# A change to a kernel

A Trainium2 kernel in raw Bass. Each change is traced through the code before it is run; then its result is given, and at the end why.

## The inputs

The reference program's inputs, by name, type and shape:

~~~text
L0_attn_x: float32 [8, 1024, 512]
L0_attn_Wq: float32 [512, 512]
L0_attn_bq: float32 [512]
L0_attn_Wk: float32 [512, 512]
L0_attn_bk: float32 [512]
L0_attn_Wv: float32 [512, 512]
L0_attn_bv: float32 [512]
L0_attn_Wo: float32 [512, 512]
L0_attn_bo: float32 [512]
L0_ffn_fast_b: float32 [16, 16]
L0_ffn_w_fc: float32 [2048, 512]
L0_ffn_w_proj: float32 [512, 2048]
L0_ffn_u: float32 [2048, 16]
L0_ffn_v: float32 [16, 512]
L0_ffn_gate: float32 []
~~~

## The kernel

This version passes the check below. Parts that the changes do not touch are left out, as marked.

~~~python
from contextlib import ExitStack
import concourse.bass as bass
from concourse import mybir
P = 128
BATCH, SEQ, D = 8, 1024, 512
HEADS, HD = 16, 32
HIDDEN, RANK = 2048, 16
WINDOW = 256
STEP = 256
TILES = STEP // P
PER_SEQ = SEQ // STEP
NSTEP = BATCH * PER_SEQ
KD = D // P
KH = HIDDEN // P
GROUP = P // HD
NGROUP = HEADS // GROUP
NPAIR = NGROUP // 2
SLOTS = NGROUP * TILES * GROUP
NKC = WINDOW // P + 1
WIN = NKC * P
RING = 2 * STEP
ST = 3 * HD
# ... lines 23 to 28 stand in the diff
XS = 2.0 ** 11
NEG = -1e38
F32, F16, BF16, U32, F8 = mybir.dt.float32, mybir.dt.float16, mybir.dt.bfloat16, mybir.dt.uint32, mybir.dt.float8e4
ALU, ACT, AX = mybir.AluOpType, mybir.ActivationFunctionType, mybir.AxisListType
# ... lines 33 to 47 left out
QK_EARLY = ({25: (0, 0), 26: (0, 1), 27: (1, 0), 28: (1, 1), 29: (2, 0), 30: (2, 1), 62: (3, 0), 63: (3, 1)},
            {40: (0, 0), 41: (0, 1), 42: (1, 0), 43: (1, 1), 44: (2, 0), 45: (2, 1), 46: (3, 0), 47: (3, 1)})
# ... lines 50 to 56 stand in the diff
LATE_LOADS, KEY_REST, THIRD_STATS = {40: 0}, {30: 1}, {60: 2}
CONST_SLOT = {86: 0, 91: 1, 93: 2, 94: 3, 95: 4, 96: 5, 115: 6, 117: 7}
# ... lines 59 to 61 left out
def need(eng, sem, value):
    if isinstance(value, int) and value <= 0:
        return
    eng.wait_ge(sem, value)
# ... lines 66 to 80 left out
def due(it, table, slot, lag, base, early=None, late=0):
# ... lines 82 to 88 left out
def prologue(it, table, slot, lag):
    entry = table.get((it.t - BEGIN) * SLOTS + slot - lag)
    if entry is not None:
        yield entry
# ... lines 93 to 99 left out
    hg, half, r = i // (2 * GROUP), i // GROUP % 2, i % GROUP
# ... lines 101 to 116 left out
def steps(nc, A, W, out):
    with ExitStack() as ctx:
        def sb(name, shape, dt):
            return ctx.enter_context(nc.sbuf_tensor(name, shape, dt))
# ... lines 121 to 131 left out
        QK3 = W["QK3"]
# ... lines 133 to 148 left out
        x2T = sb("x2T", [P, 2, KD, STEP], F16)
# ... lines 150 to 159 left out
        x2_hop = nc.dram_tensor("x2_hop", (2, TILES, P, D), F32, kind="Internal").ap()
        qk_hop = nc.dram_tensor("qk_hop", (NGROUP, P, 4 * STEP), F16, kind="Internal").ap()
        Sb = [bank("S0"), bank("S1")]
        Tb, Ob = bank("Tb"), bank("Ob")
        Fb = [bank("F0"), bank("F1")]
        Ab, Cb = bank("Ab"), bank("Cb")
        t1w, t2w = W["t1"][:], W["t2"][:]
        t1 = t1w.bitcast(F8).rearrange("p (m k n) -> p m k n", m=KH, k=KD)
        t2 = t2w.bitcast(F8).rearrange("p (m d) -> p m d", m=KH)
# ... lines 169 to 174 stand in the diff
        f_junk = x2T[:].rearrange("p a k n -> p (a k n)")
        f_masks = [b[:].rearrange("p a n -> p (a n)").bitcast(F16).rearrange("p (h w n) -> p h w n", h=2, w=2)[:, h]
# ... lines 177 to 184 left out
        u_in, u_sc, u_r, u_part, vp, vsq, idb, idn = carve(
            x1[:].rearrange("p a i d -> p (a i d)"),
            (KH * RANK, KH * RANK, KH * RANK, 3 * KH * RANK // 2, KD * LR, KD * RANK, P // 2, P // 2))
# ... lines 188 to 191 left out
        (v_in, idh, fbT, fb6, bqk, gate, red, redA, bnd, p2, inv, vss, pow_in, pow_ex, pow_out, g23, usq, s1, s2,
         h1, h2, fac, s2c, sW) = carve(
            yb[:].rearrange("p i d -> p (i d)"), (D, P // 2, RANK, LR, 2 * KD, 1, 9, 9, 9, 9, 9, 2, 2, 2, 2, 2, KH, KH,
                                                  KD, 2 * KH, 2 * KD, KH, KD, 4))
        v_in, fbT, fb6 = v_in[0:RANK], fbT[0:RANK], fb6[0:RANK]
        idh, idf = idh.bitcast(F16), W["idf"][:]
        bqk = bqk.rearrange("p (w c) -> p w c", w=2)
        h1, h2 = h1.rearrange("p (s m) -> p s m", s=2), h2.rearrange("p (s m) -> p s m", s=2)
        x_raw = xa[:].rearrange("p i d -> p (i d)").rearrange("p (k n) -> p k n", k=KD)
        x_first = V[:, 4:8].rearrange("p (t i) d -> p t i d", t=2)
        x_bank = (Tb, Ob)
        def natural_of(t):
            return x_first[:, t] if t < 2 else xa
        def split_source(t, i):
# ... lines 206 to 212 stand in the diff
            A_full Q_free V_free qk_hi_done qk_lo_done qk_out0 qk_out1 qk_out2 qk_out3 stacked0 stacked1 stacked2 stacked3
            S_full S_done S_exp lse_done isum_done shift_cd shift_a shift_b parts_hi parts_done shift_turned shift_done
            T_full T_exp T_masked PV_done OT_hi OT_lo
            xr_in0 xr_in1 y_st y_mv y_ve y_rs y_n x1_done b_st b_mv b_ve b_rs b_xn b_turned x2_out0 x2_out1 x2_in0 x2_in1 b_xh b_xl
# ... lines 217 to 223 stand in the diff
            return x2T[:, part, :, i * P:(i + 1) * P]
        def last_block(i):
            return Sb[i][:, :].rearrange("p (k n) -> p k n", k=KD)
        def landed(i):
            return r32[:, i].rearrange("p (a k j) -> p k a j", a=GROUP, k=KD)
        def w_part(w, a, c0, c1):
            return W["w"][:, w, c0:c1, a].rearrange("p c k n -> p c (k n)")
        def w_source(w, c0, c1):
            return w_raw[w].rearrange("p (c i) -> p c i", c=KD)[:, c0:c1]
# ... lines 233 to 249 left out
        def a_wait(pe, t, pos):
            if t == 2 and pos == 0:
                pe.wait_ge(M["Q_free"], t * NGROUP)
# ... lines 253 to 262 left out
        def _(sp):
# ... lines 264 to 291 left out
            def weights():
                def load_weight(w):
                    sp.dma_start(w_raw[w], A[("Wq", "Wk", "Wv", "Wo")[w]]).then_inc(M[f"w_in{w}"], 16)
                load_natural(0)
                load_weight(0)
                for k, name in enumerate(("bq", "bk")):
                    sp.dma_start(bqk[:, k, :], A[name]).then_inc(M["small0"], 16)
# ... lines 299 to 301 left out
                sp.dma_start(W["bv"][:], A["bv"].rearrange("(a d) -> a d", a=1).to_broadcast([P, D])).then_inc(M["bv_in"], 16)
                load_natural(2)
                sp.dma_start(W["bo"][:], A["bo"].rearrange("(a d) -> a d", a=1).to_broadcast([P, D])).then_inc(M["small1"], 16)
                sp.dma_start(u_in, A["u"].rearrange("(m p) r -> p m r", p=P)).then_inc(M["small1"], 16)
                sp.dma_start(v_in, A["v"]).then_inc(M["small1"], 16)
                sp.dma_start(fbT, A["fast_b"]).then_inc(M["small1"], 16)
                sp.dma_start(gate, A["gate"].rearrange("(a b) -> a b", a=1).to_broadcast([P, 1])).then_inc(M["small1"], 16)
            def late_load():
                sp.wait_ge(M["w_lo"], 4)
                sp.dma_start(w_raw[3], A["Wo"]).then_inc(M["w_in3"], 16)
            def place_shift(t, p, hg):
                n = t * NGROUP + hg
                if n == 0:
                    sp.wait_ge(M["key_rows"], 3)
# ... lines 316 to 318 left out
                sp.dma_start(QK3[ST:ST + 2 * GROUP, hg * GROUP:(hg + 1) * GROUP, 0, :],
                             rows.to_broadcast([2 * GROUP, GROUP, STEP])).then_inc(M["shift_done"], 16)
            def stage(t, hg):
                sp.wait_ge(M["qk_hi_done"], t * NGROUP + hg + 1)
                sp.wait_ge(M["qk_lo_done"], t * NGROUP + hg + 1)
# ... lines 324 to 383 left out
            for i in range(TILES):
# ... lines 385 to 397 stand in the diff
                need(pe, M["a_xl"], t * TILES)
                for k in range(KD):
                    mm = pe.transpose(x_bank[i][:, k * P:(k + 1) * P], x_first[:, t, i, k * P:(k + 1) * P], idf)
# ... lines 401 to 410 stand in the diff
                for k in range(KD):
                    mm = pe.transpose(Sb[i][:, k * P:(k + 1) * P], yb[:, i, k * P:(k + 1) * P], idf)
                mm.then_inc(M["x2_block"], 1)
            def turn_piece(n, q):
                g = 4 * n + q
                pe.wait_ge(M["f_mask"], g + 1)
                if g == 0:
                    pe.wait_ge(M["pool_ready"], 3)
                    pe.wait_ge(M["neg_ready"], 1)
                    pe.wait_ge(M["max_read"], 3)
                need(pe, M["f_back"], g - 1)
                for j in range(KD):
                    for w, sign in enumerate((idh, idn)):
                        mm = pe.matmul(Fb[g % 2][:, j * P:(j + 1) * P], f_masks[g % 4][:, w, j * P:(j + 1) * P], sign,
                                       start=(w == 0), stop=(w == 1), skip_group_check=True)
                mm.then_inc(M["f_block"], 1)
            def turn_factors(h):
                pe.wait_ge(M["u_ready"], 1)
                if h == 0:
                    pe.wait_ge(M["pool_ready"], 4)
                    pe.wait_ge(M["max_read"], 5)
                else:
                    pe.wait_ge(M["u_back"], 1)
                for j in range(8):
                    mm = pe.transpose(Cb[:, :].bitcast(BF16)[:, j * P:(j + 1) * P], u_stack[:, 8 * h + j], idb)
                mm.then_inc(M["u_block"], 1)
            def low_rank_weights():
                pe.wait_ge(M["fb6_done"], 1)
                pe.wait_ge(M["Q_free"], 2 * NGROUP)
                pe.wait_ge(M["V_free"], 2 * TILES)
                for k in range(KD):
                    mm = pe.matmul(Cb[:, k * LR:(k + 1) * LR], v_in[:, k * P:(k + 1) * P], fb6, start=True, stop=True)
                mm.then_inc(M["vp_full"], 1)
            def output_scales():
                pe.wait_ge(M["s2_ready"], 1)
                pe.wait_ge(M["f_back"], 4 * PIECES)
                for c in range(KD):
                    mm = pe.transpose(Fb[0][:, c * P:(c + 1) * P], s2c[:, c:c + 1].to_broadcast([P, P]), idf)
                mm.then_inc(M["s2_full"], 1)
            def scores(t, p, j):
# ... lines 451 to 457 left out
                for place, c in kc:
                    if runs and (c % (RING // P)) == runs[-1][1] + runs[-1][2]:
                        runs[-1][2] += 1
                    else:
                        runs.append([place, c % (RING // P), 1])
                for place, slot, n in runs:
                    mm = pe.matmul(Sb[j % 2][:, place * P:(place + n) * P], Q3[0:ST, h, qc * P:(qc + 1) * P],
                                   K3[0:ST, h, slot * P:(slot + n) * P], start=True, stop=True,
                                   skip_group_check=True)
                mm.then_inc(M["S_full"], 1)
            def scores_transposed(t, p, i):
# ... lines 469 to 475 stand in the diff
                ring = (p - 1 + half) % (RING // STEP) * STEP
                spans = ((0, 0, 0, P), (P, P, 0, STEP)) if half == 0 else ((0, 0, 0, STEP), (P, STEP, P, P))
                for key, col, q0, width in spans:
                    mm = pe.matmul(Tb[:, col:col + width], K3[:, h, ring + key:ring + key + P],
                                   Q3[:, h, q0:q0 + width], start=True, stop=True, skip_group_check=True)
                mm.then_inc(M["T_full"], 1)
            def weighted_values(t, p, pair):
# ... lines 483 to 485 left out
                if t == 0 and pair == 0:
                    pe.wait_ge(M["max_read"], 4)
# ... lines 488 to 492 left out
                for side in range(2):
                    hg = 2 * pair + side
                    last = tile_of(p, 8 * hg + 2 * GROUP - 1)[3]
                    for k, (c, blk, q0, width, back) in enumerate(spans):
                        for r in range(GROUP):
# ... lines 498 to 500 left out
                            mm = pe.matmul(Ob[r * HD:(r + 1) * HD, side * STEP + q0:side * STEP + q0 + width],
                                           V[:, c, h * HD:(h + 1) * HD], src[:, blk * P:blk * P + width],
                                           start=(k == 0), stop=(k == len(spans) - 1), skip_group_check=True)
                mm.then_inc(M["PV_done"], 1)
            def product3(outp, a, b, low=None):
                n = 0
                for pa, pb in ((0, 0), (0, 1), (1, 0)):
                    for sem, value in low[pa, pb] if low else ():
                        pe.wait_ge(M[sem], value)
                    for k in range(KD):
                        mm = pe.matmul(outp, a(pa, k), b(pb, k), start=(n == 0), stop=(n == 3 * KD - 1),
                                       skip_group_check=True)
                        n += 1
                return mm
            def values(t, i, half):
                if half == 0:
                    if t == 0:
                        pe.wait_ge(M["w_lo"], 5)
                    a_wait(pe, t, v_pos(t, i))
                    pe.wait_ge(M["a_xl"], t * TILES + i + 1)
                cols = slice(half * D // 2, (half + 1) * D // 2)
                mm = product3(a_bank(t, v_pos(t, i))[:, cols].rearrange("p (c n) -> p c n", c=2),
                              lambda a, k: turned_of(t)[:, a, k, i * P:(i + 1) * P],
                              lambda a, k: W["w"][:, 2, 2 * half:2 * half + 2, a, k, :])
                if half == 1:
                    mm.then_inc(M["A_full"], 1)
            def queries_keys(t, hg, w):
# ... lines 528 to 535 left out
                mm = product3(a_bank(t, qk_pos(t, hg))[:, w * STEP:(w + 1) * STEP],
                              lambda a, k: W["w"][:, w, hg, a, k, :],
                              lambda a, k: turned_of(t)[:, a, k, :], low)
                if w == 1:
                    mm.then_inc(M["A_full"], 1)
            def out_projection(t, i, half):
                if half == 0:
                    if t == 0:
                        pe.wait_ge(M["w_lo"], 6)
                        pe.wait_ge(M["u_back"], 2)
                        pe.wait_ge(M["V_free"], 2 * TILES)
                        pe.wait_ge(M["Q_free"], 2 * NGROUP)
# ... lines 548 to 551 left out
                cols = slice(half * D // 2, (half + 1) * D // 2)
                mm = product3(Cb[:, cols].rearrange("p (c n) -> p c n", c=2),
                              lambda a, k: OT[:, a, k, i * P:(i + 1) * P],
                              lambda a, k: W["w"][:, 3, 2 * half:2 * half + 2, a, k, :])
                if half == 1:
                    mm.then_inc(M["C_full"], 1)
            def low_rank(t):
# ... lines 559 to 562 left out
                mm = product3(Cb[0:LR, 0:STEP], lambda a, k: W["v"][:, a, k, :], lambda a, k: x2T[:, a, k, :])
                mm.then_inc(M["C_full"], 1)
            def hidden(t, m):
# ... lines 566 to 571 left out
                for half in range(2):
                    mc = 2 * m + half
                    for k in range(KD):
                        for part in range(2):
                            pe.matmul(Fb[b][:, half * STEP:(half + 1) * STEP],
                                      t1[:, mc, k, :], x2T[:, part, k, :],
                                      start=(half == 0 and k == 0 and part == 0), stop=False,
                                      skip_group_check=True)
            def hidden_low_rank(t, m):
# ... lines 581 to 583 left out
                for half in range(2):
                    mc = 2 * m + half
                    mm = pe.matmul(Fb[b][:, half * STEP:(half + 1) * STEP], W["u"][0:LR, mc * P:(mc + 1) * P],
                                   z6[:], start=False, stop=True, skip_group_check=True)
                mm.then_inc(M[f"F_full{b}"], 1)
            def ff_out(t, i, q):
# ... lines 590 to 596 left out
                for m in range(q * KH // FF2_PIECES, (q + 1) * KH // FF2_PIECES):
                    for part in range(2):
                        mm = pe.matmul(o[:, :], r2[:, part, m, i * P:(i + 1) * P], t2[:, m, :],
                                       start=(m == 0 and part == 0), stop=(m == KH - 1 and part == 1),
                                       skip_group_check=True)
                if q == FF2_PIECES - 1:
                    mm.then_inc(M[f"F_full{i}"], 1)
            def body(it):
                for s in range(SLOTS):
                    for k in prologue(it, CONST_SLOT, s, -1):
                        if k == 0:
# ... lines 608 to 619 stand in the diff
                                turn_factors(h)
                    if it.has(0):
                        scores(it.t, it.p, s)
                    for q in range(4):
                        for n in prologue(it, PIECE_SLOT, s, 7 + q):
# ... lines 625 to 630 left out
                    for t, p, (i, half) in due(it, V_SLOT, s, 0, 2, V_EARLY):
                        values(t, i, half)
# ... lines 633 to 639 stand in the diff
                    for t, p, (i, half) in due(it, WO_SLOT, s, 0, -1):
                        out_projection(t, i, half)
# ... lines 642 to 653 left out
            weights()
            run_iterations(pe, body)
# ... lines 656 to 661 stand in the diff
                               scale=sW[:, w:w + 1]).then_inc(M["w_hi"], 1)
# ... lines 663 to 672 stand in the diff
                weight_hi(1, 0, 1)
                weight_hi(0, 1, KD)
                weight_hi(1, 1, KD)
# ... lines 676 to 678 left out
                for reg, col in ((c_score, 12), (c_q, 0), (c_k, 1)):
                    act.reg_load(reg, W["c"][0:1, col:col + 1].bitcast(U32))
# ... lines 681 to 719 left out
            def log_sums(t, hg):
# ... lines 721 to 723 left out
                act.wait_ge(M["lse_done"], t * NGROUP + hg + 1)
                act.activation(isum[:, hg % 2, :], lse[:, hg % 2, :], ACT.Exp, scale=-1.0).then_inc(M["isum_done"], 1)
            def exponentials_transposed(t, p, i):
# ... lines 727 to 731 left out
                if tile == 10:
                    act.wait_ge(M["w_lo"], 6)
# ... lines 734 to 744 left out
            def a_hi(t, i):
# ... lines 746 to 750 left out
                cols = slice(i * P, (i + 1) * P)
                act.activation(turned_of(t)[:, 0, :, cols], split_source(t, i), ACT.Copy).then_inc(M["a_xh"], 1)
# ... lines 753 to 770 left out
            def z_first(t):
                act.wait_ge(M["C_full"], (t + 1) * NC)
                act.activation(z_h[:], Cb[0:LR, 0:STEP], ACT.Copy).then_inc(M["z_hi"], 1)
# ... lines 774 to 785 left out
            def square_hi(t, m):
                act.wait_ge(M[f"F_free{m % 2}"], t * NF + m // 2 + 1)
                need(act, M["F_full1"], t * NF)
                act.activation(r2[:, 0, 2 * m:2 * m + 2, :].rearrange("p m n -> p (m n)"), r32[:, m % 2],
                               ACT.Square).then_inc(M["r2_hi"], 1)
            def body(it):
                for s in range(SLOTS):
# ... lines 793 to 818 left out
                    for w in prologue(it, WO_HI, s, 0):
                        weight_hi(w)
                    for q in range(4):
                        for n in prologue(it, PIECE_SLOT, s, q):
# ... lines 823 to 827 left out
                        if t == NSTEP - 1:
                            b_hi(t, i)
# ... lines 830 to 835 stand in the diff
                    ok, t, p, i = lagged(it, s, LAG_OT_HI)
                    if ok and i % 16 == 15:
# ... lines 838 to 845 left out
        def _(v):
            count = {}
            def then(ins, sem="dve_step"):
                count[sem] = count.get(sem, 0) + 1
                ins.then_inc(M[sem], 1)
                v.wait_ge(M[sem], count[sem])
            def leading_power(c0, c1):
                then(v.tensor_scalar(p2[:, c0:c1].bitcast(U32), bnd[:, c0:c1].bitcast(U32), 0x7F800000, None,
                                     ALU.bitwise_and))
            def inverse_powers(c0, c1, least=1e-20):
                then(v.tensor_scalar(bnd[:, c0:c1], bnd[:, c0:c1], least, None, ALU.max))
                leading_power(c0, c1)
                then(v.reciprocal(inv[:, c0:c1], p2[:, c0:c1]))
# ... lines 859 to 869 stand in the diff
                n = 2 * (c0 > 0) + w if w < 2 else 2 + w
                v.wait_ge(M["w_hi"], n + 1)
                v.scalar_tensor_tensor(w_part(w, 1, c0, c1), w_source(w, c0, c1), sW[:, w:w + 1], w_part(w, 0, c0, c1),
# ... lines 873 to 879 stand in the diff
                                       ALU.mult, ALU.mult)
                v.scalar_tensor_tensor(c[:, 12:13], p2[:, 4:5], float(HD) ** -0.5 * 2.0 ** (-2 * QK_BITS), p2[:, 5:6],
# ... lines 882 to 884 left out
                v.tensor_scalar(W["bqs"][:, 0, :], bqk[:, 0, :], inv[:, 4:5], 2.0 ** QK_BITS, ALU.mult, ALU.mult)
                then(v.tensor_scalar(W["bqs"][:, 1, :], bqk[:, 1, :], inv[:, 5:6], 2.0 ** QK_BITS, ALU.mult, ALU.mult),
                     "qk_consts")
            def value_consts():
# ... lines 889 to 935 stand in the diff
                v.wait_ge(M["pool_ready"], 5)
            def thresholds(n):
                s, h, w, c0 = (s1, h1, 4, 4 * n) if n < 4 else (s2, h2, 1, n - 4)
                mean = w / (4.0 * D)
# ... lines 940 to 942 left out
                then(v.tensor_scalar(s[:, c0:c0 + w], s[:, c0:c0 + w], mean, EPS, ALU.mult, ALU.max))
            def ternary(n, q):
                g, c0 = 4 * n + q, 4 * n + q if n < 4 else n - 4
                need(v, M["f_block"], g - 3)
                cols, h = slice(q * D, (q + 1) * D), h1 if n < 4 else h2
# ... lines 948 to 950 left out
            def ffn_consts(k):
                c = W["c"]
                if k == 0:
# ... lines 954 to 957 left out
                    v.tensor_reduce(vss[:, 0:1], vsq, AX.XY, ALU.add).then_inc(M["col_max"], 1)
                if k == 1:
                    read_columns(4, redA[:, 8:9], 0, 1, ALU.max)
                    read_columns(4, vss[:, 1:2], 1, 2, ALU.add).then_inc(M["max_read"], 1)
                    v.wait_ge(M["max_read"], 5)
                    v.tensor_tensor(pow_in[:, 0:1], redA[:, 7:8], vss[:, 1:2], ALU.mult)
                    v.scalar_tensor_tensor(g23[:, 0:1], gate, -1.0, gate, ALU.mult, ALU.max)
                    v.tensor_copy(pow_in[:, 1:2], vss[:, 1:2]).then_inc(M["pow_in_done"], 1)
# ... lines 966 to 985 left out
                if k == 7:
                    v.wait_ge(M["s2_full"], 1)
                    v.tensor_copy(W["s2"][:], Fb[0][:, :]).then_inc(M["s2_done"], 1)
# ... lines 989 to 1005 left out
            def out_lo(t, pair):
                v.wait_ge(M["OT_hi"], t * NPAIR + pair + 1)
                hi, lo = (OT[:, part, 2 * pair:2 * pair + 2, :].rearrange("p h n -> p (h n)") for part in range(2))
                v.tensor_tensor(lo, Ob[:, :], hi, ALU.subtract).then_inc(M["OT_lo"], 1)
# ... lines 1010 to 1030 left out
            def a_lo(t, i):
                v.wait_ge(M["a_xh"], t * TILES + i + 1)
                cols = slice(i * P, (i + 1) * P)
                v.tensor_tensor(turned_of(t)[:, 1, :, cols], split_source(t, i), turned_of(t)[:, 0, :, cols],
                                ALU.subtract).then_inc(M["a_xl"], 1)
            def v_evacuate(t, p, i):
# ... lines 1037 to 1040 left out
                v.scalar_tensor_tensor(V[:, p * TILES + i, :], a_bank(t, v_pos(t, i))[:, :], W["c"][:, 2:3], W["bv"][:],
                                       ALU.mult, ALU.add).then_inc(M["V_free"], 1)
            def qk_hi(t, hg):
                v.wait_ge(M["Q_free"], t * NGROUP + hg + 1)
# ... lines 1045 to 1052 left out
            def y_evacuate(t, i):
                v.wait_ge(M["C_full"], t * NC + i + 1)
                need(v, M[f"stored{i}"], (t - 1) * 16)
                v.scalar_tensor_tensor(yb[:, i], Cb[:, :], W["c"][:, 4:5], W["bo"][:], ALU.mult,
                                       ALU.add).then_inc(M["C_free"], 1)
            def y_stats(t, i):
# ... lines 1059 to 1061 left out
                v.tensor_scalar(lnve[:, 1, :], lnmv[:, 1, 1:2], EPS, None, ALU.add).then_inc(M["y_ve"], 1)
            def y_norm(t, i):
# ... lines 1064 to 1067 left out
                if t == NSTEP - 1:
# ... lines 1069 to 1071 left out
                    v.tensor_tensor(x, yb[:, i], x, ALU.add).then_inc(M["x1_done"], 1)
# ... lines 1073 to 1083 left out
            def b_turn(t, i):
# ... lines 1085 to 1087 left out
                v.transpose(sq32[:, i].rearrange("p (b k j) -> p k b j", b=GROUP, k=KD),
                            yb[:, i].rearrange("p (k b j) -> p k b j", k=KD, b=GROUP)).then_inc(M["b_turned"], 1)
# ... lines 1090 to 1095 left out
            def z_rest(t):
                v.wait_ge(M["z_hi"], t + 1)
                need(v, M["z_done"], t)
                v.scalar_tensor_tensor(z_r[:], z_h[:], W["zsel"][0:LR, 0:1], Cb[0:LR, 0:STEP], ALU.mult,
                                       ALU.add).then_inc(M["z_r1"], 1)
            def z_last(t):
                v.wait_ge(M["z_mid"], t + 1)
                need(v, M["F_full1"], t * NF - 1)
                v.scalar_tensor_tensor(z6[:], z_m[:], W["zsel"][0:LR, 1:2], z_r[:], ALU.mult,
                                       ALU.add).then_inc(M["z_done"], 1)
# ... lines 1106 to 1110 left out
            def c_evacuate(t, i):
# ... lines 1112 to 1115 left out
                v.tensor_tensor(yc[:, i, :], Fb[i][:, :], W["s2"][:], ALU.mult).then_inc(M[f"F_free{i}"], 1)
            def c_stats(t, i):
# ... lines 1118 to 1120 left out
                v.tensor_scalar(lnve[:, 3, :], lnmv[:, 3, 1:2], EPS, None, ALU.add).then_inc(M["c_ve"], 1)
            def c_norm(t, i):
# ... lines 1123 to 1126 left out
                if n == NSTEP * TILES - 1:
                    v.wait_ge(M["c_n"], n + 1)
                    v.tensor_tensor(yc[:, i, :], yc[:, i, :], x1[:, (NSTEP - 1) % 2, i, :], ALU.add).then_inc(M["c_out"], 1)
            def body(it):
                for s in range(SLOTS):
# ... lines 1132 to 1187 left out
                    for w in prologue(it, KEY_REST, s, 0):
                        weight_lo(w, 1, KD)
                    for t in prologue(it, SECOND_STATS, s, 0):
# ... lines 1191 to 1198 stand in the diff
                    for w in prologue(it, VALUE_SCALE, s, 0):
                        value_scale()
                    for t in prologue(it, SECOND_LO, s, 0):
                        for i in range(TILES):
                            a_lo(t, i)
                    for t in prologue(it, THIRD_STATS, s, 0):
                        for i in range(TILES):
                            a_stats(t, i)
                    for w in prologue(it, VALUE_LO, s, 0):
                        weight_lo(w)
                    for w in prologue(it, VALUE_CONSTS, s, 0):
# ... lines 1210 to 1226 left out
        def _(g):
# ... lines 1228 to 1235 left out
            def a_norm(t, i):
# ... lines 1237 to 1240 left out
                mean, rs = (xrows[:, i * P:(i + 1) * P, c].rearrange("p (k n) -> p k n", k=1).to_broadcast([P, KD, P])
# ... lines 1242 to 1245 left out
            def weights():
                g.memset(W["nhalf"][:], -0.5).then_inc(W["consts"], 1)
                g.memset(idf, 0.0)
                g.memset(W["mask"][:], 0.0)
# ... lines 1250 to 1255 stand in the diff
                                pattern=[[-1, P]], channel_multiplier=1).then_inc(M["pool_ready"], 1)
                g.wait_ge(M["pool_ready"], 2)
                g.tensor_copy(idh, idf).then_inc(M["pool_ready"], 1)
                g.tensor_copy(idb, idf).then_inc(M["pool_ready"], 1)
                for part in range(2):
                    last = g.affine_select(out=W["ksel"][:], in_=W["ksel"][:], compare_op=ALU.not_equal, fill=KAPPA,
                                           base=-ST - part * GROUP, pattern=[[-1, GROUP]], channel_multiplier=1)
                    last.then_inc(M["key_rows"], 1)
                    g.wait_ge(M["key_rows"], part + 1)
                g.memset(QK3[ST:P, :, 0, :], 0.0).then_inc(M["key_rows"], 1)
                g.wait_ge(M["key_rows"], 3)
# ... lines 1267 to 1272 left out
                for col, group in ((0, 3), (1, 5)):
                    zs = W["zsel"][:, col:col + 1]
# ... lines 1275 to 1280 stand in the diff
                    ins.then_inc(M["pool_step"], 1)
                    g.wait_ge(M["pool_step"], n)
                if k == 4:
                    g.wait_ge(M["fac_done"], 1)
                    step(g.tensor_tensor(u_sc, u_in, fac.rearrange("p (m o) -> p m o", o=1).to_broadcast([P, KH, RANK]),
# ... lines 1286 to 1324 left out
            def qk_lo(t, hg):
                g.wait_ge(M["qk_hi_done"], t * NGROUP + hg + 1)
                g.tensor_tensor(qkp[:, hg % 2, :, 1], qk32[:, hg % 2], qkp[:, hg % 2, :, 0],
                                ALU.subtract).then_inc(M["qk_lo_done"], 1)
            def first_residual(t, p, i):
# ... lines 1330 to 1334 left out
                g.tensor_tensor(x1[:, p % 2, i, :], yb[:, i], x1[:, p % 2, i, :], ALU.add).then_inc(M["x1_done"], 1)
# ... lines 1336 to 1339 left out
            def second_residual(t, p, i):
# ... lines 1341 to 1344 left out
                g.tensor_tensor(yc[:, i, :], yc[:, i, :], x1[:, p % 2, i, :], ALU.add).then_inc(M["c_out"], 1)
# ... lines 1346 to 1389 left out
def build(nc, A, out):
    with ExitStack() as ctx:
        def sb(name, shape, dt):
            return ctx.enter_context(nc.sbuf_tensor(name, shape, dt))
        W = {
            "w": sb("w_attn", [P, 4, KD, 2, KD, P], F16),
            "t1": sb("t1", [P, KH * KD * P // 4], F32),
            "t2": sb("t2", [P, KH * D // 4], F32),
            "u": sb("u_T", [P, HIDDEN], BF16),
            "v": sb("v_T", [P, 2, KD, LR], F16),
            "bo": sb("bo_rows", [P, D], F32), "bv": sb("bv_rows", [P, D], F32),
            "s2": sb("s2_rows", [P, D], F32),
            "mask": sb("mask", [P, WIN], F32),
            "idf": sb("idf", [P, P], F32),
            "nhalf": sb("nhalf", [P, 1], F32), "zsel": sb("zsel", [P, 2], F32),
            "c": sb("scales", [P, 14], F32), "c1": sb("c1", [P, KH], F32),
# ... lines 1406 to 1411 stand in the diff
def kernel(**inputs):
# ... lines 1413 to 1417 left out
    for name, a in inputs.items():
        short = name.replace("L0_attn_", "").replace("L0_ffn_", "")
        a = np.ascontiguousarray(a)
        if short in ("Wq", "Wk", "Wv", "Wo"):
            a = np.ascontiguousarray(a.reshape(KD, P, KD, P).transpose(3, 0, 2, 1)).reshape(P, KD * D)
# ... lines 1423 to 1439 left out
~~~

## The check

Each version is built for the chip and then run in the instruction-level simulator with its race detector on. The run must end, and the outputs must be finite and agree with the reference within bounds. A version can fail by a data race, a semaphore race, a deadlock, NaN or inf, wrong values, a read of memory that it has not written, or a refusal by the build. The simulator fills memory that was never written with NaN and refuses most reads of bytes that still belong to an earlier tile.

## Change 1, to the kernel above

~~~diff
--- before.py
+++ after.py
@@ -23,6 +23,7 @@
 HALF = GROUP * TILES // 2
 KAPPA = 2.0 ** 15
 QK_BITS = 11
+ROOT = 2.0 ** 64
 LR = 6 * RANK
 EXP_LN_SET = "natural_log_exp_and_others"
 EPS = 1e-5
@@ -50,7 +51,7 @@
 V_EARLY = ({68: (0, 0), 69: (0, 1), 70: (1, 0), 71: (1, 1)}, {48: (0, 0), 49: (0, 1), 50: (1, 0), 51: (1, 1)})
 FIRST_STACK = {35: 0, 37: 1, 39: 2, 73: 3}
 SECOND_STATS, SECOND_ROWS, SECOND_TURN, SECOND_HI, SECOND_LO = {30: 1}, {31: 1}, {32: 1}, {33: 1}, {36: 1}
-VALUE_MAX, VALUE_TURN, VALUE_SCALE, VALUE_HI, VALUE_LO, VALUE_CONSTS = {31: 2}, {33: 2}, {34: 2}, {39: 2}, {62: 2}, {66: 2}
+VALUE_MAX, VALUE_TURN, VALUE_SCALE, VALUE_HI, VALUE_LO, VALUE_CONSTS = {27: 2}, {30: 2}, {32: 2}, {34: 2}, {62: 2}, {66: 2}
 WO_MAX, WO_TURN, WO_SCALE, WO_HI, WO_LO = {74: 3}, {79: 3}, {79: 3}, {82: 3}, {83: 3}
 PIECE_SLOT = {60: 0, 64: 1, 70: 2, 75: 3, 82: 4, 86: 5, 93: 6, 100: 7}
 PIECE_LOAD = {65: 2, 67: 3, 69: 4, 79: 5, 84: 6, 95: 7}
@@ -169,6 +170,7 @@
         r2w = r2[:].rearrange("p a m n -> p (a m n)")
         PTw = PT[:].rearrange("p t b n -> p (t b n)")
         w_raw = [t1w, PTw[:, 8 * D:12 * D], t2w, PTw[:, 8 * D:12 * D]]
+        w_squares = [W["sq"][:], x2T[:].rearrange("p a k n -> p (a k n)").bitcast(BF16), W["sq"][:], W["sq"][:]]
         r2_raw = [r2w.bitcast(F32)[:, h * 4 * D:(h + 1) * 4 * D] for h in range(2)]
         v_raw = V[:, 4:8].rearrange("p c d -> p (c d)")
         f_raw = [PTw[:, 0:4 * D], PTw[:, 4 * D:8 * D], r2_raw[0], r2_raw[1], v_raw, r2_raw[0], r2_raw[1], r2_raw[0]]
@@ -206,7 +208,7 @@
             return x_bank[i][:, :].rearrange("p (k n) -> p k n", k=KD) if t < 2 else x_raw[:, :, i * P:(i + 1) * P]
         def turned_of(t):
             return OT if t == 1 else xT
-        names = """w_in0 w_in1 w_in2 w_in3 small0 bv_in small1 pool_ready key_rows key_placed w_hi w_lo w_scale col_max turned_max
+        names = """w_in0 w_in1 w_in2 w_in3 small0 bv_in small1 pool_ready key_rows key_placed key_copied w_hi w_lo w_scale w_square col_max turned_max
             max_read qk_consts attn_consts f_in0 f_in1 f_in2 f_in3 f_in4 f_in5 f_in6 f_in7 f_sums f_mask f_block f_back neg_ready
             dve_step fac_done pool_step fb6_done vp_full pow_in_done pow_done s2_ready s2_full s2_done u_ready u_block u_back
             xn_in0 xn_in1 xn_in2 xt_in a_nat x_block x2_block a_st a_mv a_ve a_rs stat_out stat_in a_sub a_xn a_xh a_xl
@@ -217,7 +219,7 @@
             C_full C_free z_hi z_r1 z_mid z_done F_full0 F_full1 F_free0 F_free1 r2_hi r2_sq r2_lo
             c_st c_mv c_ve c_rs c_n c_out stored0 stored1""".split()
         M = {n: sem(n) for n in names}
-        column_bank = (Fb[0], Fb[0], Fb[0], Ob, Cb)
+        column_bank = (Fb[0], Fb[1], Fb[0], Ob, Cb)
         def x2_blocks(part, i):
             return x2T[:, part, :, i * P:(i + 1) * P].rearrange("p k (a j) -> p k a j", a=GROUP)
         def x2_last(part, i):
@@ -385,13 +387,30 @@
                 sp.wait_ge(M[f"stored{i}"], 16 * NSTEP)
         @block.tensor
         def _(pe):
-            def turn_columns(k, cols):
-                pe.wait_ge(M["col_max"], k + 1)
-                need(pe, M["max_read"], k)
-                if k == 3:
+            def turn_columns(k, cols, j0=0):
+                pe.wait_ge(M["col_max"], (0, 1, 0, 2, 3)[k])
+                for j, c in enumerate(cols):
+                    mm = pe.transpose(column_bank[k][:, (j0 + j) * P:(j0 + j + 1) * P], c.to_broadcast([P, P]), idf)
+                return mm
+            def low_rank_columns():
+                pe.wait_ge(M["max_read"], 4)
+                turn_columns(4, [red[:, 8:9], vss[:, 0:1]]).then_inc(M["turned_max"], 1)
+            def row_norms(w):
+                if w == 2:
+                    pe.wait_ge(M["max_read"], 1)
+                if w == 3:
                     pe.wait_ge(M["a_xl"], 2 * TILES)
-                for j, c in enumerate(cols):
-                    mm = pe.transpose(column_bank[k][:, j * P:(j + 1) * P], c.to_broadcast([P, P]), idf)
+                for half in range(2):
+                    pe.wait_ge(M["w_square"], 2 * w + half + 1)
+                    sq = w_squares[w].rearrange("p (c k n) -> p c k n", c=KD, k=KD)
+                    for k in range(KD):
+                        mm = pe.matmul(column_bank[w][:, 0:2 * P].rearrange("p (c n) -> p c n", c=2), W["ones"][:],
+                                       sq[:, 2 * half:2 * half + 2, k, :], start=(half == 0 and k == 0),
+                                       stop=(half == 1 and k == KD - 1), skip_group_check=True)
+                if w == 1:
+                    mm = turn_columns(1, [red[:, c:c + 1] for c in range(2, 4)], 2)
+                if w == 3:
+                    mm = turn_columns(3, [red[:, 7:8]], 2)
                 mm.then_inc(M["turned_max"], 1)
             def turn_x(t, i):
                 pe.wait_ge(M["a_nat"], t * TILES + i + 1)
@@ -401,10 +420,10 @@
                 mm.then_inc(M["x_block"], 1)
             def weights():
                 pe.wait_ge(M["pool_ready"], 2)
-                turn_columns(0, [red[:, 0:1]])
+                row_norms(0)
                 for i in range(TILES):
                     turn_x(0, i)
-                turn_columns(1, [red[:, c:c + 1] for c in range(1, 4)])
+                row_norms(1)
             def turn_last(t, i):
                 pe.wait_ge(M["b_xn"], t * TILES + i + 1)
                 pe.wait_ge(M["S_done"], NSTEP * SLOTS)
@@ -469,7 +488,8 @@
                 hg, half, r, n = tile_of(p, i)
                 h = hg * GROUP + r
                 if t == 0 and r == 0:
-                    pe.wait_ge(M["key_placed"], GROUP)
+                    pe.wait_ge(M["key_placed"], GROUP // 2)
+                    pe.wait_ge(M["key_copied"], GROUP // 2)
                 if r == 0:
                     pe.wait_ge(M["shift_done"], (t * NGROUP + hg + 1) * 16)
                 need(pe, M["T_exp"], tiles_before(t, p) + n)
@@ -608,12 +628,12 @@
                             low_rank_weights()
                     for k in prologue(it, CONST_SLOT, s, 3):
                         if k == 0:
-                            turn_columns(4, [red[:, 8:9], vss[:, 0:1]])
+                            low_rank_columns()
                     for k in prologue(it, CONST_SLOT, s, 1):
                         if k == 6:
                             output_scales()
                     for k in prologue(it, WO_TURN, s, 0):
-                        turn_columns(k, [red[:, c:c + 1] for c in range(6, 8)])
+                        row_norms(k)
                     for h in range(2):
                         for k in prologue(it, CONST_SLOT, s, 4 + 2 * h):
                             if k == 5:
@@ -633,7 +653,7 @@
                     for t, p, (hg, w) in due(it, QK_SLOT, s, 0, 2, QK_EARLY):
                         queries_keys(t, hg, w)
                     for k in prologue(it, VALUE_TURN, s, 0):
-                        turn_columns(k, [red[:, 4:5]])
+                        row_norms(k)
                     for t in prologue(it, SECOND_TURN, s, 0):
                         for i in range(TILES):
                             turn_x(t, i)
@@ -656,6 +676,13 @@
         @block.scalar
         def _(act):
             c_score, c_q, c_k = (act.alloc_register(n) for n in ("c_score", "c_q", "c_k"))
+            def weight_squares(w):
+                act.wait_ge(M[f"w_in{w}"], 16)
+                if w > 1:
+                    act.wait_ge(M["turned_max"], w)
+                for half in range(2):
+                    cols = slice(half * 2 * D, (half + 1) * 2 * D)
+                    act.activation(w_squares[w][:, cols], w_raw[w][:, cols], ACT.Square).then_inc(M["w_square"], 1)
             def weight_hi(w, c0=0, c1=KD):
                 act.wait_ge(M["w_scale"], w + 1)
                 act.activation(w_part(w, 0, c0, c1), w_source(w, c0, c1), ACT.Identity,
@@ -663,10 +690,12 @@
             def weights():
                 act.preload_act_table_set(EXP_LN_SET)
                 act.wait_ge(M["key_rows"], 2)
-                for r in range(GROUP):
+                for r in range(GROUP // 2):
                     act.activation(QK3[ST:P, r:HEADS:GROUP, 1:, :].rearrange("p h b n -> p h (b n)"),
                                    W["ksel"][ST:P, r:r + 1].rearrange("p (h n) -> p h n", n=1).to_broadcast([P - ST, NGROUP, RING]),
                                    ACT.Copy).then_inc(M["key_placed"], 1)
+                weight_squares(0)
+                weight_squares(1)
                 weight_hi(0, 0, 1)
                 for i in range(TILES):
                     a_hi(0, i)
@@ -830,6 +859,10 @@
                     for t, p, (hg, w) in due(it, QK_SLOT, s, 1, 2, QK_EARLY, 1):
                         if w == 1:
                             qk_bias(t, hg)
+                    for w in prologue(it, VALUE_MAX, s, 0):
+                        weight_squares(w)
+                    for w in prologue(it, WO_MAX, s, 0):
+                        weight_squares(w)
                     for t in prologue(it, SECOND_HI, s, 0):
                         for i in range(TILES):
                             a_hi(t, i)
@@ -859,11 +892,13 @@
             def read_columns(k, dst, j0, j1, op):
                 v.wait_ge(M["turned_max"], k + 1)
                 return v.tensor_reduce(dst, column_bank[k][:, j0 * P:j1 * P].rearrange("p (j n) -> p j n", n=P), AX.X, op)
-            def weight_max(w, col):
-                v.wait_ge(M[f"w_in{w}"], 16)
-                return v.tensor_reduce(red[:, col:col + 1], w_raw[w], AX.X, ALU.max, apply_absolute_value=True)
+            def read_norm(w, col):
+                v.wait_ge(M["turned_max"], w + 1)
+                return v.tensor_reduce(redA[:, col:col + 1], column_bank[w][:, 0:2 * P], AX.X, ALU.max)
             def weight_scale(w, col):
-                then(v.tensor_scalar(bnd[:, w:w + 1], redA[:, col:col + 1], 2.0 ** -14, 1e-24, ALU.mult, ALU.max))
+                root = redA[:, col:col + 1].bitcast(U32)
+                then(v.tensor_scalar(root, root, 1, None, ALU.logical_shift_right))
+                then(v.tensor_scalar(bnd[:, w:w + 1], redA[:, col:col + 1], ROOT * 2.0 ** -14, 1e-21, ALU.mult, ALU.max))
                 leading_power(w, w + 1)
                 v.reciprocal(sW[:, w:w + 1], p2[:, w:w + 1]).then_inc(M["w_scale"], 1)
             def weight_lo(w, c0=0, c1=KD):
@@ -873,7 +908,8 @@
                                        ALU.mult, ALU.subtract).then_inc(M["w_lo"], 1)
             def query_key_consts():
                 c = W["c"]
-                then(v.scalar_tensor_tensor(bnd[:, 4:6], redA[:, 0:2], 1.01 * D, redA[:, 2:4], ALU.mult, ALU.add))
+                then(v.scalar_tensor_tensor(bnd[:, 4:6], redA[:, 0:2], 1.01 * ROOT * D ** 0.5, redA[:, 2:4], ALU.mult,
+                                            ALU.add))
                 inverse_powers(4, 6, 1.0)
                 v.scalar_tensor_tensor(c[:, 0:2], inv[:, 4:6], 2.0 ** QK_BITS / XS, p2[:, 0:2], ALU.mult, ALU.mult)
                 v.scalar_tensor_tensor(c[:, 3:4], p2[:, 4:5], -(float(HD) ** -0.5) * 2.0 ** (-2 * QK_BITS), p2[:, 5:6],
@@ -889,47 +925,45 @@
                 c = W["c"]
                 v.wait_ge(M["bv_in"], 16)
                 then(v.tensor_reduce(redA[:, 5:6], W["bv"][:], AX.X, ALU.max, apply_absolute_value=True))
-                then(v.scalar_tensor_tensor(bnd[:, 6:7], redA[:, 4:5], 1.01 * D, redA[:, 5:6], ALU.mult, ALU.add))
-                inverse_powers(6, 7)
+                then(v.scalar_tensor_tensor(bnd[:, 6:7], redA[:, 4:5], 1.01 * ROOT * D ** 0.5, redA[:, 5:6], ALU.mult,
+                                            ALU.add))
+                inverse_powers(6, 7, 1e-15)
                 v.scalar_tensor_tensor(c[:, 2:3], inv[:, 6:7], 2.0 ** 14 / XS, p2[:, 2:3], ALU.mult, ALU.mult)
                 then(v.tensor_scalar(W["bv"][:], W["bv"][:], inv[:, 6:7], 2.0 ** 14, ALU.mult, ALU.mult))
-            def value_max():
-                weight_max(2, 4).then_inc(M["col_max"], 1)
             def value_scale():
-                read_columns(2, redA[:, 4:5], 0, 1, ALU.max).then_inc(M["max_read"], 1)
+                read_norm(2, 4).then_inc(M["max_read"], 1)
                 v.wait_ge(M["max_read"], 3)
                 weight_scale(2, 4)
             def output_max():
                 v.wait_ge(M["small1"], 5 * 16)
                 then(v.tensor_tensor(u_sc, u_in, u_in, ALU.mult))
                 then(v.tensor_reduce(usq, u_sc, AX.X, ALU.add))
-                v.tensor_reduce(red[:, 7:8], usq, AX.X, ALU.max)
-                weight_max(3, 6).then_inc(M["col_max"], 1)
+                v.tensor_reduce(red[:, 7:8], usq, AX.X, ALU.max).then_inc(M["col_max"], 1)
                 then(v.tensor_copy(fb6.rearrange("p (g r) -> p g r", g=6),
                                    fbT.rearrange("p (g r) -> p g r", g=1).to_broadcast([RANK, 6, RANK])), "fb6_done")
             def output_scale():
-                read_columns(3, redA[:, 6:8], 0, 2, ALU.max).then_inc(M["max_read"], 1)
+                read_norm(3, 6)
+                read_columns(3, redA[:, 7:8], 2, 3, ALU.max).then_inc(M["max_read"], 1)
                 v.wait_ge(M["max_read"], 4)
                 weight_scale(3, 6)
                 then(v.scalar_tensor_tensor(W["c"][:, 4:5], p2[:, 6:7], 2.0 ** -14, p2[:, 3:4], ALU.mult, ALU.mult))
             def weights():
                 for i in range(TILES):
                     a_stats(0, i)
-                weight_max(0, 0).then_inc(M["col_max"], 1)
                 for i in range(TILES):
                     a_rows(0, i)
-                read_columns(0, redA[:, 0:1], 0, 1, ALU.max).then_inc(M["max_read"], 1)
+                v.wait_ge(M["small0"], 32)
+                v.tensor_reduce(red[:, 2:4], bqk, AX.X, ALU.max, apply_absolute_value=True).then_inc(M["col_max"], 1)
+                read_norm(0, 0).then_inc(M["max_read"], 1)
                 v.wait_ge(M["max_read"], 1)
                 weight_scale(0, 0)
-                v.wait_ge(M["small0"], 32)
-                v.tensor_reduce(red[:, 2:4], bqk, AX.X, ALU.max, apply_absolute_value=True)
-                weight_max(1, 1).then_inc(M["col_max"], 1)
+                weight_lo(0, 0, 1)
                 for i in range(TILES):
                     a_lo(0, i)
-                read_columns(1, redA[:, 1:4], 0, 3, ALU.max).then_inc(M["max_read"], 1)
+                read_norm(1, 1)
+                read_columns(1, redA[:, 2:4], 2, 4, ALU.max).then_inc(M["max_read"], 1)
                 v.wait_ge(M["max_read"], 2)
                 weight_scale(1, 1)
-                weight_lo(0, 0, 1)
                 weight_lo(1, 0, 1)
                 query_key_consts()
                 weight_lo(0, 1, KD)
@@ -1191,8 +1225,6 @@
                         for i in range(TILES):
                             a_stats(t, i)
                         v.tensor_scalar(idn, idf, -1.0, None, ALU.mult).then_inc(M["neg_ready"], 1)
-                    for w in prologue(it, VALUE_MAX, s, 0):
-                        value_max()
                     for t in prologue(it, SECOND_ROWS, s, 0):
                         for i in range(TILES):
                             a_rows(t, i)
@@ -1250,6 +1282,7 @@
                 g.memset(W["zsel"][:], -1.0)
                 g.memset(W["ksel"][:], 0.0)
                 g.memset(parts[:], 0.0)
+                g.memset(W["ones"][:], 1.0)
                 g.memset(pow_ex, 0.5).then_inc(M["pool_ready"], 1)
                 g.wait_ge(M["pool_ready"], 1)
                 g.affine_select(out=idf, in_=idf, compare_op=ALU.not_equal, fill=1.0, base=0,
@@ -1275,6 +1308,12 @@
                     last = g.affine_select(out=zs, in_=zs, compare_op=ALU.is_ge, fill=0.0, base=-group * RANK,
                                            pattern=[[0, 1]], channel_multiplier=1)
                 last.then_inc(M["pool_ready"], 1)
+                g.wait_ge(M["pool_ready"], 5)
+                for r in range(GROUP // 2, GROUP):
+                    g.tensor_copy(QK3[ST:P, r:HEADS:GROUP, 1:, :].rearrange("p h b n -> p h (b n)"),
+                                  W["ksel"][ST:P, r:r + 1].rearrange("p (h n) -> p h n", n=1).to_broadcast([P - ST, NGROUP, RING])
+                                  ).then_inc(M["key_copied"], 1)
+                    g.wait_ge(M["key_copied"], r - GROUP // 2 + 1)
                 g.wait_ge(M["qk_consts"], 1)
             def low_rank_factors(k):
                 def step(ins, n):
@@ -1406,6 +1445,8 @@
             "bqs": sb("bqs", [P, 2, KD], F32),
             "QK3": sb("QK3", [P, HEADS, 1 + RING // STEP, STEP], F16),
             "ksel": sb("ksel", [P, GROUP], F32),
+            "sq": sb("w_squares", [P, KD * D], BF16),
+            "ones": sb("ones", [P, P], BF16),
             "consts": ctx.enter_context(nc.semaphore("consts_ready")),
         }
         steps(nc, A, W, out)
~~~

### Trace

1. The hunks in diff order.
 - `ROOT = 2.0 ** 64` is added. The VALUE slots move to 27/30/32/34.
 - `w_squares` uses new `W["sq"]` for w = 0, 2, 3 and x2T viewed as BF16 for w = 1.
 - Semaphores `key_copied` and `w_square` are added. `column_bank[1]` becomes Fb[1].
 - PE: `turn_columns` takes `j0`; `low_rank_columns` and `row_norms` are new and are called in place of the old turns. The key wait is split.
 - ACT: `weight_squares` is added, two of four key copies are dropped, and there are calls at VALUE_MAX and WO_MAX.
 - DVE: `read_norm` replaces `weight_max`; a shift is added in `weight_scale`; bounds change; `weights` is reordered; `value_max` goes.
 - Pool: memset of `ones`, and two key copies.
 - Allocations: `sq` [P, 2048] BF16 and `ones` [P, P] BF16.

2. Shapes. x2T has 2·4·256 = 2048 F16 elements per partition, so its BF16 view has 2048, equal to KD·D. `w_raw[0]` is t1w with 16·4·128/4 = 2048 columns. Each half of the squares is `half * 2 * D` to `(half + 1) * 2 * D`, 1024 columns, which in "p (c k n)" is c = 0, 1 and then c = 2, 3. PE reads `sq[:, 2 * half:2 * half + 2, k, :]` after `w_square` reaches 2w+half+1, so each half is awaited exactly. The matmul is BF16 by BF16, 256 output columns, inside one bank. Legal.

3. Does the sum run over the right index? The host transposes (a,b,c,d) to (d,a,c,b): the partition and the third index come from W's second dimension, while a and b come from its first. Summing over partitions and k therefore gives one squared norm per row of W. Both halves target columns 0:256, with `start` only on half 0, k 0. Each row of chunk c is thus added to its counterpart in chunk c+2: the sum of two squares, still at least each one. An upper bound remains one, so this is looseness, not an error.

4. Arithmetic of the root. A float 2^E has exponent field E+127; shifting the word right by one gives about 2^(E/2 − 63.5), with linear-mantissa error of about 6%. Multiplying by 2^64 gives 1.3 to 1.5 times the square root, above BF16's rounding loss. The shift has U32 on both sides; the Trainium skill's page on DVE scalar operands says logical shifts are exact on the raw lane and immediates are raw patterns. For `sW`, p2 is at least half of bnd, so |w|·sW ≤ 2·2^14/1.3, below 2^15: no F16 overflow.
 The Q bound becomes norm·sqrt(D)·1.01 + bias, which is Cauchy's inequality for a normalised x of norm sqrt(D). For typical weights it is about as tight as 512·max. A zero row gives 0, then the floor 1e-21. It closes on finite, accurate values.

5. `turned_max`: row_norms 0, 1, 2, 3 give 1, 2, 3, 4, and `low_rank_columns` gives 5. `read_norm(w)` waits w+1 and `read_columns(4)` waits 5. `turn_columns` itself no longer increments, and each caller does so once.
 `col_max`: the bias reduce gives 1, `output_max` 2, and `ffn_consts(0)` 3; the tuple `(0, 1, 0, 2, 3)` asks 1 for k=1, 2 for k=3, 3 for k=4.
 `max_read`: 1, 2, 3, 4, 5 as before. Each semaphore has one incrementing engine, so the waits are not ambiguous.

6. Does `sq` get overwritten while still read? w=2 is written after `turned_max` 2, so after row_norms(0); w=3 after `turned_max` 3, so after row_norms(2). MATMULs complete in program order by the Trainium skill's TensorE page, so the increment on the last matmul covers its predecessors. Closed by `act.wait_ge(M["turned_max"], w)`.

7. x2T also serves as `f_junk`. Its writing lines are left out. Piece work starts at slot 60. Either plausible writer is past `turned_max` 2: DVE waits for it in `read_norm(1, 1)`, and ACT waits `w_scale` 2 in `weight_hi(1, 0, 1)`. The reader is therefore finished. No printed line writes x2T earlier.

8. PSUM banks.
 - Fb[0]: row_norms(2) waits `max_read` 1, after the DVE read of norm 0. Pieces wait `max_read` 3.
 - Fb[1]: squares go to 0:256 and two bias transposes to 256:512. The transposes may clear written bits, but the sum is complete and data are kept. DVE reads 0:2·P and then blocks 2 to 4, after `turned_max` 2. The same `max_read` 3 covers the first piece in Fb[1].
 - Ob: row_norms(3) waits `a_xl` 2·TILES, so the x blocks there are consumed; weighted values wait `max_read` 4, which follows both reads.
 - Cb: `low_rank_columns` retains `max_read` 4.
 No two engines meet on a bank in these accesses.

9. Startup order, for a cycle. ACT: key copies, squares 0 and 1, `weight_hi(0, 0, 1)`, a_hi. PE: row_norms(0) needs `w_square` 2, then turn_x, then row_norms(1) with `w_square` 4 and `col_max` 1. DVE: stats, rows, `col_max` 1, norm 0, scale 0, then `weight_lo(0, 0, 1)`, which needs `w_hi` 1 (n = 0). ACT gives that after scale 0 and before a_hi. DVE then does a_lo, then norm 1. Nothing waits backwards. The `w_lo` order stays Q first chunk, K first chunk, Q rest, K rest. The Wk load lines are left out.

10. Middle slots. ACT at 27 squares Wv, PE at 30 sums, DVE at 32 scales, ACT at 34 forms the high half. Could PE be blocked before 30 by DVE's 32? Queries at 28 may need the K rest, and `KEY_REST` is at DVE slot 30, before 32. Queries at 29 and 30 need a bank evacuation by ACT of an earlier group, whose call lags two slots. a_hi at 33 precedes a_lo at DVE 36. For Wo: ACT 74, PE 79, DVE 79, ACT 82; the load is at slot 40 after `w_lo` 4. No cycle in the printed lines.

11. Key rows. ACT places r = 0, 1 and Pool r = 2, 3, all in partitions 96 to 127, strided by head. Pool reads `ksel` on the same partitions after `key_rows` 3, and the PE waits both counts of 2. `pool_ready` reaches 5 with the `zsel` increment just above, so that wait ends. The copies touch slots 1:, the memset slot 0; all disjoint.

12. `ones` is memset before `pow_ex`, whose increment makes `pool_ready` 1; PE waits 2. Each Q7 core handles its own partitions in sequence, and completion joins all eight, so the memset is landed. Closed.

13. DVE operands: red columns 0, 1, 4 and 6 are no longer written, and printed reads take only 2:4, 7 and 8. `read_norm(3, 6)` has no increment of its own; the following reduce carries it on the strict FIFO, and `max_read` 4 is awaited before the shift. `redA[:, 2:4]` comes from transposed blocks 2 and 3, `redA[:, 7:8]` from block 2, matching `j0` = 2.

14. Raw buffers: squares read `w_raw[w]` on ACT ahead of `weight_hi(w)`, on whose count the overwriting chain (`w_lo` 4, 5, 6) rests. Growth is 4096 + 256 bytes per partition; the total cannot be formed because allocations are left out.

15. Weighing: no fault is found. The riskiest new access is the reuse of x2T for the squares of Wk, closed by `turned_max` 2 through `w_scale` for ACT and directly for DVE. What remains is the unprinted space total and hidden load order. The forecast is a pass.

Verdict before the run: it passes the check (chance of passing: 83 in 100).

### Result

The version passed the check.

## Why change 1 passed

A near version failed with a data race:

~~~text
RaceCondition: Serialization hazard (Pool instruction with Q7 core 6 reading SBUF partitions 96-111 then Pool instruction with Q7 core 0 reading SBUF partitions 96-111): the earlier instruction is Pool instruction #24 and engine Pool is only synchronized with Pool instructions through #19 when the current instruction issues; two Q7 cores both reading, or both writing, the same 16 SBUF partitions at the same time can corrupt data and hang the Pool engine (seen on trn2 hardware). Make the Pool engine wait for the earlier instruction's completion before it issues the current one.
Earlier instruction:
[cut]
~~~

From that version to this one:

~~~diff
--- before.py
+++ after.py
@@ -209,5 +209,5 @@
         def turned_of(t):
             return OT if t == 1 else xT
-        names = """w_in0 w_in1 w_in2 w_in3 small0 bv_in small1 pool_ready key_rows key_placed w_hi w_lo w_scale w_square col_max turned_max
+        names = """w_in0 w_in1 w_in2 w_in3 small0 bv_in small1 pool_ready key_rows key_placed key_copied w_hi w_lo w_scale w_square col_max turned_max
             max_read qk_consts attn_consts f_in0 f_in1 f_in2 f_in3 f_in4 f_in5 f_in6 f_in7 f_sums f_mask f_block f_back neg_ready
             dve_step fac_done pool_step fb6_done vp_full pow_in_done pow_done s2_ready s2_full s2_done u_ready u_block u_back
@@ -489,5 +489,6 @@
                 h = hg * GROUP + r
                 if t == 0 and r == 0:
-                    pe.wait_ge(M["key_placed"], GROUP)
+                    pe.wait_ge(M["key_placed"], GROUP // 2)
+                    pe.wait_ge(M["key_copied"], GROUP // 2)
                 if r == 0:
                     pe.wait_ge(M["shift_done"], (t * NGROUP + hg + 1) * 16)
@@ -1308,8 +1309,10 @@
                                            pattern=[[0, 1]], channel_multiplier=1)
                 last.then_inc(M["pool_ready"], 1)
+                g.wait_ge(M["pool_ready"], 5)
                 for r in range(GROUP // 2, GROUP):
                     g.tensor_copy(QK3[ST:P, r:HEADS:GROUP, 1:, :].rearrange("p h b n -> p h (b n)"),
                                   W["ksel"][ST:P, r:r + 1].rearrange("p (h n) -> p h n", n=1).to_broadcast([P - ST, NGROUP, RING])
-                                  ).then_inc(M["key_placed"], 1)
+                                  ).then_inc(M["key_copied"], 1)
+                    g.wait_ge(M["key_copied"], r - GROUP // 2 + 1)
                 g.wait_ge(M["qk_consts"], 1)
             def low_rank_factors(k):
~~~

The place where this could most easily have broken is the two new Pool copies of `W["ksel"][ST:P, r:r + 1]`. ST is 96, and a Pool instruction's cores are counted from the operand's start, so core 0 reads partitions 96-111. In an instruction starting at partition 0, core 6 reads them.

The near version failed on that pairing: #24 reads 96-111 with core 6, a later instruction reads them with core 0, and Pool was synchronized only through #19. The message names no source lines. Likely #24 is the last `g.affine_select(out=zs, in_=zs, ...)` and the later one the first copy.

The line that keeps it right is `g.wait_ge(M["pool_ready"], 5)`. That `affine_select` carries the fifth `pool_ready` increment, so its completion precedes the copies.

The per-copy `key_copied` waits, for 1 and 2, order the copies before later Pool work. The separate semaphore lets Pool count only its own copies, since ACT increments `key_placed`. Neither effect alone was run.

The GPSIMD page says consecutive Pool instructions are no barrier between cores, and describes stale reads. The read-against-read rule comes from the message, which reports it seen on trn2.

The trace in hindsight. The forecast was right, but no step decided this risk.

Step 11 reached the copies and the deciding wait, yet used it only for "so that wait ends". It never compared core maps at starts 0 and 96.

Step 12's "Each Q7 core handles its own partitions in sequence" holds for the start-0 memsets there, not across a change of start. Step 15 named x2T riskiest; the near run points at the Pool copies.

One false step: step 4, "A zero row gives 0, then the floor 1e-21". `read_norm` takes the maximum over all columns, so one zero row does not bring the floor in.

Steps 7, 9, 10 and 14 leaned on left-out lines. The pass settles the doubts on space and load order for this build and simulator run.

To carry over. When a change adds a Pool compute instruction whose operand starts at a partition other than 0, work out which core touches each 16 partitions in it and in the neighbouring Pool instructions.
